# A change to a kernel

A Trainium2 kernel in raw Bass. Each change is traced through the code before it is run; then its result is given, and at the end why.

## The inputs

From the reference program:

~~~python
kernel_name = 'mk_perceiver_d1_seqx_r2_420c5b'
~~~

The reference program's inputs, by name, type and shape:

~~~text
x: float32 [8, 64, 512]
ctx_1024: float32 [8, 1601, 512]
L0_xattn_Wq: float32 [512, 512]
L0_xattn_Wk: float32 [512, 512]
L0_xattn_Wv: float32 [512, 512]
L0_xattn_gru_wih: float32 [1536, 512]
L0_xattn_gru_whh: float32 [1536, 512]
L0_xattn_gru_bih: float32 [1536]
L0_xattn_gru_bhh: float32 [1536]
L0_xattn_slot_norm_w: float32 [512]
L0_xattn_input_norm_w: float32 [512]
L0_attn_Wqkv: float32 [1536, 512]
L0_attn_bqkv: float32 [1536]
L0_attn_Wo: float32 [512, 512]
L0_attn_bo: float32 [512]
L0_ffn_router_w: float32 [512, 8]
L0_ffn_router_b: float32 [8]
L0_ffn_routed_w1: float32 [8, 512, 256]
L0_ffn_routed_w3: float32 [8, 512, 256]
L0_ffn_routed_w2: float32 [8, 256, 512]
L0_ffn_shared_w1: float32 [2, 512, 256]
L0_ffn_shared_w3: float32 [2, 512, 256]
L0_ffn_shared_w2: float32 [2, 256, 512]
~~~

## The kernel

This version passes the check below. Parts that the changes do not touch are left out, as marked.

~~~python
from contextlib import ExitStack
import concourse.bass as bass
from concourse import mybir
F32 = mybir.dt.float32
F16 = mybir.dt.float16
BF16 = mybir.dt.bfloat16
I32 = mybir.dt.int32
ALU = mybir.AluOpType
ACT = mybir.ActivationFunctionType
AX = mybir.AxisListType.X
P = 128
B, K, D, M = 8, 64, 512, 1601
DC = D // P
# ... lines 14 to 17 left out
ITERS = 3
# ... lines 19 to 21 left out
ROWS = B * K
RT = ROWS // P
WS = 128.0
# ... lines 25 to 28 left out
HC = 16
HD = D // HC
# ... lines 31 to 34 left out
NE, NS = 8, 2
HH = 2
# ... lines 37 to 72 left out
def layernorm(dve, st, src, dst, stats, mv, small, ready):
    for t in range(RT):
        n = st(dve.bn_stats(stats[:, t], src[:, t]))
    st.after(n)
    for t in range(RT):
        n = st(dve.bn_aggr(mv[:, t], stats[:, t]))
    st.after(n)
    normalise(dve, st, src, dst, mv, small, ready)
def normalise(dve, st, src, dst, mv, small, ready):
# ... lines 82 to 84 left out
    for t in range(RT):
        dve.tensor_scalar(dst[:, t], src[:, t], mv[:, t, 0:1], rstd[:, t:t + 1], ALU.subtract,
                          ALU.mult).then_inc(ready, 1)
def split_passes(lhs, rhs):
    return [(lhs(0), rhs(0)), (lhs(0), rhs(1)), (lhs(1), rhs(0))]
# ... lines 90 to 101 left out
def recurrence(nc, c, dram, slots, rows, big, e):
    cleared = []
    with ExitStack() as ctx:
# ... lines 105 to 140 left out
        rz = [scratch[:, n, 0:512] for n in range(2)]
        cand = [scratch[:, n, 512:768].rearrange("p (c k) -> p c k", c=DC) for n in range(2)]
        h_squared = cand
        chunk_sum = [scratch[:, n, 768:832] for n in range(2)]
        diff = [scratch[:, n, 0:256].rearrange("p (c k) -> p c k", c=DC) for n in range(2)]
        in_unit1 = unit[1][:].rearrange("p s d -> p (s d)")
        raw_at = [in_unit1.bitcast(F32)[:, j * DC * D:(j + 1) * DC * D].rearrange("p (c d) -> p c d", c=DC) for j in range(3)]
        wqkv_raw = [raw_at[1], raw_at[2], raw_at[0]]
        in_whhT = whhT[:].rearrange("p a c m -> p (a c m)")
        w_qk = in_whhT[:, 0:16 * D].rearrange("p (j i c d) -> p j i c d", j=2, i=2, c=DC)
        wqkv_s = [w_qk[:, 0], w_qk[:, 1], in_unit1[:, 18 * D:].rearrange("p (i c d) -> p i c d", i=2, c=DC)]
        wihT = unit[2][:].rearrange("p s d -> p (s d)")[:, 0:2 * DC * G3].rearrange("p (i c g) -> p i c g", i=2, c=DC)
        wih_raw = words(ctxT[0])[:, 0:GC * D].rearrange("p (g d) -> p g d", g=GC)
        whh_halves = ctxT[1][:].rearrange("p c m -> p (c m)").rearrange("p (s d) -> p s d", d=D)
        f32row = in_whhT[:, 16 * D:20 * D].bitcast(F32).rearrange("p (i d) -> p i d", i=2)
        xr = scratch[:].rearrange("p n w -> p (n w)").rearrange("p (t d) -> p t d", t=RT)
        h0_rows = in_whhT[:, 0:4 * 2 * D].bitcast(F32).rearrange("p (t d) -> p t d", t=RT)
        early = qa[:].rearrange("p n w -> p (n w)").bitcast(F32)
        w_in_row, bias_rows = early[:, 0:D], early[:, D:D + P]
        bias_hi = early[:, D + P:D + P + P // 2].bitcast(F16)
        vec_rows = early[0:2 * DC, D + P + P // 2:D + 2 * P + P // 2]
        w_slot, w_in = vecs[:, 0:DC], vecs[:, DC:2 * DC]
        score = [e.psum[:, 2 * n:2 * n + 2].rearrange("p a b -> p (a b)") for n in range(2)]
# ... lines 164 to 169 stand in the diff
            return score[0][:, 512 * (t % 2):512 * (t % 2) + 512]
        def raw_tile(b, t):
            return tail[:] if t == MT - 1 else unit[b % 3][:, 2 * t + 2:2 * t + 4].rearrange("p s d -> p (s d)").bitcast(F32)
        def high_half(b, t):
            return unit[b % 3][:, hi_at(t)]
        def low_half(b, t):
            return unit[b % 3][:, lo_at(t)]
        def first_of(b):
            return h0_rows[:, b // 2].rearrange("p (c n k) -> p n c k", c=DC, n=2)[:, b % 2] if b < 2 else h_next[:]
        def result(b):
            return slots[:, b // 2, :, b % 2 * K:b % 2 * K + K] if b >= 6 else diff[b % 2]
        wqk_in, wv_in, small_in, bias_in, x_in, whh_in = (sem(n) for n in ("wqk_in", "wv_in", "small_in", "bias_in", "x_in", "whh_in"))
        wih_in = [sem(f"wih_in{g}") for g in range(3)]
        consts_done, picks, zeroed = sem("consts_done"), sem("picks"), sem("zeroed")
        vecs_turned, vecs_out, bias_out = sem("vecs_turned"), sem("vecs_out"), sem("bias_out")
        qkv_hi, qkv_split = sem("qkv_hi"), sem("qkv_split")
        turned, turned_hi, turned_lo = sem("turned"), sem("turned_hi"), sem("turned_lo")
        folded, folded_f32, folded_hi, folded_lo = (sem(n) for n in ("folded", "folded_f32", "folded_hi", "folded_lo"))
        whh_hi, whh_lo = sem("whh_hi"), sem("whh_lo")
        whh_turned = [sem(f"whh_turned{g}") for g in range(2)]
        xn_ready, xT_done, h0_ready = (sem(n) for n in ("xn_ready", "xT_done", "h0_ready"))
        h0_stored = sem("h0_stored")
# ... lines 192 to 241 left out
        def _(sp):
# ... lines 243 to 250 left out
            def turn_context(b):
                n = b % 2
                if b >= 2:
                    sp.wait_ge(scored[n], ITERS * (b // 2))
                for g, (first, end) in enumerate(TURNS):
                    highs, lows = before_half(end)
                    sp.wait_ge(tile_high, b * MT + highs)
                    sp.wait_ge(tile_low, b * MT + lows)
                    sp.dma_start_transpose(ctxT[n][:, DC * first:DC * end], unit[b % 3][:, first:end].rearrange("p s d -> p (s d)"))\
                        .then_inc(tile_turned[n][g], 16)
            sp.dma_start(wqkv_raw[0], dram.Wq.rearrange("(c p) d -> p c d", p=P)).then_inc(wqk_in, 16)
            sp.dma_start(wqkv_raw[1], dram.Wk.rearrange("(c p) d -> p c d", p=P)).then_inc(wqk_in, 16)
            sp.dma_start(w_in_row, dram.input_norm_w.partition_broadcast(P)).then_inc(small_in, 16)
            sp.dma_start(xr, dram.x.rearrange("b k d -> (b k) d").rearrange("(t p) d -> p t d", p=P)).then_inc(x_in, 16)
            sp.dma_start(wqkv_raw[2], dram.Wv.rearrange("(c p) d -> p c d", p=P)).then_inc(wv_in, 16)
            def load_wih(g):
                sp.dma_start(wih_raw[:, DC * g:DC * (g + 1)], dram.gru_wih[g * D:(g + 1) * D, :]
                             .rearrange("(c p) d -> p c d", p=P)).then_inc(wih_in[g], 16)
            load_wih(0)
            sp.wait_ge(zeroed, 2)
            load_context(0)
            load_tail(0)
            load_wih(1)
# ... lines 274 to 280 stand in the diff
            sp.wait_ge(tile_low, MT)
            load_tail(1)
            for g, (first, end, highs, lows) in enumerate(((0, 16, 9, 7), (16, 2 * GC, GC, GC))):
                if g == 0:
                    sp.wait_ge(h0_stored, 16)
                    sp.wait_ge(h_lo[1], 1)
                sp.wait_ge(whh_hi, highs)
                sp.wait_ge(whh_lo, lows)
                sp.dma_start_transpose(whhT[:, first:end].rearrange("p a c m -> p (a c) m"),
                                       whh_halves[:, first:end].rearrange("p s d -> p (s d)")).then_inc(whh_turned[g], 16)
            sp.wait_ge(folded, NF)
            load_context(2)
            for g in range(2):
                sp.wait_ge(whh_turned[g], 16)
            turn_context(1)
            sp.wait_ge(tile_low, 2 * MT)
            load_tail(2)
            for b in range(2, B):
                turn_context(b)
                if b + 1 < B:
                    sp.wait_ge(updated[b % 2], ITERS * (b // 2))
                    load_context(b + 1)
                    sp.wait_ge(tile_low, (b + 1) * MT)
# ... lines 304 to 316 left out
        def _(pool):
            for at, src in ((0, dram.slot_norm_w), (DC, dram.input_norm_w)):
                pool.dma_start(vec_rows[at:at + DC, :], src.rearrange("(c p) -> c p", p=P)).then_inc(vec_in, 16)
# ... lines 320 to 328 left out
            for half in range(2):
                at = 32 * half
                for dst, src in ((0, bih[0:2 * DC]), (2 * DC, bhh[0:2 * DC]), (4 * DC, bhh[2 * DC:GC]), (5 * DC, bih[2 * DC:GC])):
                    pool.dma_start(bias_rows[at + dst:at + dst + src.shape[0], :], src).then_inc(bias_in, 16)
# ... lines 333 to 335 left out
            for part, (first, others) in enumerate(((0, (2 * DC, 32, 32 + 2 * DC)), (4 * DC, (32 + 4 * DC,)))):
                pool.tensor_copy(c.pick[:, part], one_of(first)).then_inc(picks, 1)
                for k, other in enumerate(others):
                    pool.wait_ge(picks, 4 * part + k + 1)
                    pool.tensor_tensor(c.pick[:, part], c.pick[:, part], one_of(other), ALU.add).then_inc(picks, 1)
            st = Steps(pool, pool_done)
            def norms(b):
                pool.wait_ge(rows_seeded, b + 1)
                rsqrt_on(pool, st, ssq[:], rrow[:], rtmp[:], rpoly[:], normed)
            def slot_root(n, step):
                v, y, t, u = (root[n][:, j] for j in range(4))
                pool.wait_ge(seeded[n], step)
                rsqrt_on(pool, st, v, y, t, u, rooted[n])
            norms(0)
            slot_root(0, 1)
            pool.wait_ge(folded, NF)
            pool.dma_start(unit[1][:, 18:HALVES].rearrange("p s d -> p (s d)").bitcast(F32),
                           dram.ctx[1][8 * P:12 * P, :].rearrange("(p t) d -> p (t d)", t=4)).then_inc(late_in, 16)
            slot_root(1, 1)
            norms(1)
            slot_root(0, 2)
            for r in range(1, ROUNDS):
                if r > 1:
                    slot_root(1, r)
                for name in ("w4", "w7"):
                    if name == "w7" and r + 2 < ROUNDS:
                        slot_root(0, r + 2)
                    if norms_in(r, name) is not None:
# ... lines 364 to 375 stand in the diff
            def b_row(f):
                act.wait_ge(folded, f + 1)
                act.activation(fold_dst(f, 0), fold_bank(f), ACT.Copy, scale=w_in[:, f % DC:f % DC + 1]).then_inc(folded_hi, 1)
            def turned_block(t):
                act.wait_ge(turned, t + 1)
                act.activation(wihT[:, 0, :, t * P:(t + 1) * P], turn_bank(t).rearrange("p (c g) -> p c g", c=DC), ACT.Copy,
                               scale=WS).then_inc(turned_hi, 1)
            def x_out(t):
                act.wait_ge(xT_done, t + 1)
                act.copy(h0_rows[:, t], x_bank(t)).then_inc(h0_ready, 1)
            def whh_high(a, b):
                act.wait_ge(whh_in, 16)
                for g in range(a, b):
                    if g >= 2:
                        act.wait_ge(whh_lo, g - 1)
                    act.activation(whh_halves[:, whh_hi_at(g)], whh_raw(g), ACT.Copy, scale=WS).then_inc(whh_hi, 1)
            def squared(b, first, end):
                for t in range(first, end):
                    if t == 0:
                        act.wait_ge(ctx_in[b % 3], 16 * (3 * (b // 3) + 3 - (b % 3 == 1)))
                    if b == 1 and t == 8:
                        act.wait_ge(late_in, 16)
                    if t == MT - 1:
# ... lines 399 to 403 left out
            def high_tiles(b, first, end):
                for t in range(first, end):
# ... lines 406 to 409 left out
                    act.activation(high_half(b, t), raw_tile(b, t), ACT.Copy, scale=rrow[:, t:t + 1]).then_inc(tile_high, 1)
            def slots_out(n, src):
                act.copy(hs[n][:, 0], src).then_inc(h_hi[n], 1)
                act.activation(h_squared[n], src, ACT.Square).then_inc(h_sq[n], 1)
# ... lines 414 to 425 left out
            def exponentials(n, step):
                act.wait_ge(shifted[n], step)
                act.activation(e32[n], e32[n], ACT.Exp, scale=SLOT_SCALE).then_inc(expd[n], 1)
# ... lines 429 to 431 left out
            def gates_out(n, step):
                act.wait_ge(gated[n], step)
                act.activation(rz[n], gate[n][:, 0, :], ACT.Tanh, scale=0.5 / WS).then_inc(rz_tanh[n], 1)
                act.wait_ge(cand_sum[n], step)
                act.activation(cand[n], cand[n], ACT.Tanh, scale=1.0 / WS).then_inc(cand_tanh[n], 1)
# ... lines 437 to 450 left out
            def one_round(r):
# ... lines 452 to 457 left out
                if both:
                    exponentials(0, r + 1)
                    place(r, "w0")
                    attn_high(0, r + 1)
                place(r, "w4")
                if not both:
                    act.wait_ge(updated[0], ITERS * PAIRS)
                    w_high(act, big, e.psum[:, w_bank[0]], wT_half(0, 0), 0)
                exponentials(1, r)
                place(r, "w5")
                attn_high(1, r)
                place(r, "w2")
                if not both:
                    for j in range(1, DC):
                        w_high(act, big, e.psum[:, w_bank[j]], wT_half(j, 0), j)
                if both:
                    gates_out(0, r + 1)
                    slots_on(0, r + 1)
                place(r, "w3")
                place(r, "w7")
                gates_out(1, r)
                slots_on(1, r)
# ... lines 480 to 490 stand in the diff
            squared(0, 0, 4)
            for t in range(4, 8):
                turned_block(t)
                squared(0, t, t + 1)
            for t in range(RT):
                x_out(t)
            first_slots(0)
            first_slots(1)
            for t in range(8, GC):
                turned_block(t)
                squared(0, t, t + 1)
            squared(0, MT - 1, MT)
            act.wait_ge(h0_ready, RT)
            act.dma_start(h0_d.rearrange("p t c n k -> p (t c n k)"), h0_rows.rearrange("p t d -> p (t d)")).then_inc(h0_stored, 16)
            act.wait_ge(vecs_out, 1)
            for i in range(GC):
                b_row(DC + i)
                high_tiles(0, min(2 * i, MT), min(2 * i + 2, MT))
                if i >= GC // 2:
                    whh_high(2 * i - GC, 2 * i - GC + 2)
                    squared(1, i - GC // 2, i - GC // 2 + 1)
                if i == 9:
                    exponentials(0, 1)
            act.wait_ge(h0_stored, 16)
            load_next(2)
            squared(1, 6, 8)
            attn_high(0, 1)
            squared(1, 8, MT)
            high_tiles(1, 0, 10)
            gates_out(0, 1)
            slots_on(0, 1)
            high_tiles(1, 10, MT)
            for r in range(1, ROUNDS):
                one_round(r)
# ... lines 525 to 535 stand in the diff
                                         wihT[:, 0, :, t * P:(t + 1) * P], ALU.mult, ALU.subtract).then_inc(turned_lo, 1)
            def a_row(f):
# ... lines 538 to 545 stand in the diff
                dve.wait_ge(folded_hi, f + 1)
                dve.scalar_tensor_tensor(fold_dst(f, 1), fold_bank(f), w_in[:, f % DC:f % DC + 1], fold_dst(f, 0),
                                         ALU.mult, ALU.subtract).then_inc(folded_lo, 1)
            def whh_low(a, b):
                for g in range(a, b):
                    dve.wait_ge(whh_hi, g + 1)
                    if g == GC - 1:
                        dve.wait_ge(whh_lo, g)
                    dve.scalar_tensor_tensor(whh_halves[:, whh_lo_at(g)], whh_raw(g), WS, whh_halves[:, whh_hi_at(g)],
                                             ALU.mult, ALU.subtract).then_inc(whh_lo, 1)
            def norms(b):
                dve.wait_ge(squares, (b + 1) * MT)
                st.after(st(dve.tensor_scalar(ssq[:], ssq[:], 1.0 / D, RMS_EPS, ALU.mult, ALU.add)))
                root_seed(dve, st, ssq[:], rrow[:], rows_seeded)
            def low_tiles(b, first, end):
                for t in range(first, end):
                    dve.wait_ge(tile_high, b * MT + t + 1)
                    if t == MT - 1:
                        dve.wait_ge(tile_low, b * MT + t)
                    dve.scalar_tensor_tensor(low_half(b, t), raw_tile(b, t), rrow[:, t:t + 1], high_half(b, t),
                                             ALU.mult, ALU.subtract).then_inc(tile_low, 1)
            def slots_low(n, event):
                if event > ITERS * PAIRS:
                    return
                src = h[n] if (event - 1) % ITERS else first_of(2 * ((event - 1) // ITERS) + n)
                dve.wait_ge(h_hi[n], event)
                dve.tensor_tensor(hs[n][:, 1], src, hs[n][:, 0], ALU.subtract).then_inc(h_lo[n], 1)
# ... lines 573 to 577 left out
            def seed(n, step):
                v, y = (root[n][:, j] for j in range(2))
                dve.wait_ge(sq_summed[n], step)
                st.after(st(dve.tensor_scalar(v, score[n][:, 448:512], WS * WS / D, RMS_EPS * WS * WS, ALU.mult, ALU.add)))
                root_seed(dve, st, v, y, seeded[n])
            def q_out(n, step):
# ... lines 584 to 586 left out
                st.after(st(dve.tensor_tensor(q32[n], score[n][:, 512:768].rearrange("p (c k) -> p c k", c=DC),
                                              y.unsqueeze(1).to_broadcast([P, DC, K]), ALU.mult)))
                st.after(st(dve.tensor_copy(qs[n][:, 0], q32[n])))
                dve.tensor_tensor(qs[n][:, 1], q32[n], qs[n][:, 0], ALU.subtract).then_inc(q_split[n], 1)
            def softmax_shift(n, step):
                s = score[n][:, 0:MT * K].rearrange("p (t k) -> p t k", k=K)
# ... lines 593 to 596 left out
                dve.tensor_tensor(e32[n], s, rowmax[n].unsqueeze(2).to_broadcast([P, MT, K]),
                                  ALU.subtract).then_inc(shifted[n], 1)
# ... lines 599 to 609 left out
            def softmax_low(n, step):
                dve.wait_ge(attn_hi[n], step)
                dve.wait_ge(attn_summed[n], step)
                dve.tensor_tensor(attn[n][1], e32[n], attn[n][0], ALU.subtract).then_inc(attn_lo[n], 1)
            def total_out(n, step):
                r = attn_sum[n]
                dve.wait_ge(total_done[n], step)
                st.after(st(dve.tensor_scalar(r, score[n][:, 960:1024], RMS_EPS * AS, None, ALU.add)))
                return st(dve.reciprocal(r, r))
            def update_out(n, step, inverted):
# ... lines 620 to 622 left out
                st.after(st(dve.tensor_tensor(q32[n], score[n][:, 0:256].rearrange("p (c k) -> p c k", c=DC),
                                              r.unsqueeze(1).to_broadcast([P, DC, K]), ALU.mult)))
                st.after(st(dve.tensor_copy(qs[n][:, 0], q32[n])))
                dve.tensor_tensor(qs[n][:, 1], q32[n], qs[n][:, 0], ALU.subtract).then_inc(u_split[n], 1)
# ... lines 627 to 631 left out
            def new_slots(n, step):
# ... lines 633 to 635 left out
                st.after(st(dve.tensor_tensor(diff[n], h[n], cand[n], ALU.subtract)))
# ... lines 637 to 643 left out
            def one_round(r):
# ... lines 645 to 673 left out
                place(r, "w2")
                if both:
                    candidate(0, r + 1)
                inverted = total_out(1, r)
                if not both:
                    for t in range(DONE):
                        norm_tile(dve, rows, rows_n, e, ln_small, t, big.xn_ready)
                    for j in range(DC):
                        w_low(dve, big, e.psum[:, w_bank[j]], wT_half(j, 1), wT_half(j, 0), j)
                if both:
                    new_slots(0, r + 1)
                    slots_low(0, r + 2)
                    chunk_sums(0, r + 2)
                update_out(1, r, inverted)
                if r + 2 < ROUNDS:
                    seed(0, r + 2)
                row_norms(r, "w7")
                place(r, "w3")
                place(r, "w7")
                if r + 2 < ROUNDS:
                    q_out(0, r + 2)
                candidate(1, r)
# ... lines 696 to 721 stand in the diff
            for t in range(4, 8):
                turned_block(t)
            dve.wait_ge(bias_in, 8 * 16)
            st.after(st(dve.tensor_scalar(bias_hi, bias_rows, WS, None, ALU.mult)))
            dve.tensor_copy(c.bias16[:], bias_hi).then_inc(bias_out, 1)
            dve.wait_ge(bias_out, 1)
            dve.scalar_tensor_tensor(c.bias16[32:64, :], bias_rows[32:64, :], WS, bias_hi[32:64, :], ALU.mult,
                                     ALU.subtract).then_inc(bias_out, 1)
            slots_low(0, 1)
            slots_low(1, 1)
            chunk_sums(0, 1)
            chunk_sums(1, 1)
            for t in range(8, GC):
                turned_block(t)
            norms(0)
            seed(0, 1)
            for i in range(GC):
                b_row(DC + i)
                low_tiles(0, min(2 * i, MT), min(2 * i + 2, MT))
                if i == 3:
                    q_out(0, 1)
                if i >= GC // 2:
# ... lines 744 to 755 left out
            slots_low(0, 2)
            chunk_sums(0, 2)
            low_tiles(1, 10, MT)
            seed(0, 2)
            q_out(0, 2)
            for r in range(1, ROUNDS):
                one_round(r)
        @block.tensor
        def _(pe):
            def turn(t):
                if t % DC == 0:
                    pe.wait_ge(wih_in[t // DC], 16)
                if t >= 4:
                    pe.wait_ge(turned_lo, t - 3)
                for dc in range(DC):
                    mm = pe.transpose(turn_bank(t)[:, dc * P:(dc + 1) * P], wih_raw[:, t, dc * P:(dc + 1) * P], c.ident32[:])
                mm.then_inc(turned, 1)
            def fold(f, lhs, rhs):
                if f >= 2:
                    pe.wait_ge(folded_f32 if f - 2 < DC else folded_lo, f - 1)
                n = 0
                for ec in range(DC):
                    for a, b in split_passes(lambda i: lhs(i, ec), lambda i: rhs(i, ec)):
# ... lines 779 to 789 stand in the diff
                pe.wait_ge(xn_ready, t + 1)
                if t >= 2:
                    pe.wait_ge(h0_ready, t - 1)
                for dc in range(DC):
                    mm = pe.transpose(x_bank(t)[:, dc * P:(dc + 1) * P], xr[:, t, dc * P:(dc + 1) * P], c.ident32[:])
                mm.then_inc(xT_done, 1)
            def chunks(dst, weights, operand, start):
                for o in range(len(dst)):
                    for dc in range(DC):
                        for a, b in split_passes(lambda i: weights(i, dc, o), lambda i: operand[:, i, dc]):
                            mm = pe.matmul(dst[o], a, b, start=start, stop=True, skip_group_check=True)
                            start = False
                return mm
            def slot_squares(n, step):
                pe.wait_ge(chunks_summed[n], step)
                pe.matmul(score[n][:, 448:512], c.ones32[:], chunk_sum[n], start=True, stop=True, skip_group_check=True)\
                    .then_inc(sq_summed[n], 1)
            def query(n, step):
                pe.wait_ge(h_hi[n], step)
                pe.wait_ge(h_lo[n], step)
                chunks([score[n][:, 512 + o * K:512 + (o + 1) * K] for o in range(DC)],
                       lambda i, dc, o: A[:, i, dc, o * P:(o + 1) * P], hs[n], True).then_inc(q_done[n], 1)
            def gate_cols(n, g):
# ... lines 813 to 825 left out
            def scores(n, step, first=0, end=MT):
# ... lines 827 to 829 left out
                for t in range(first, end):
# ... lines 831 to 834 left out
                    for dc in range(DC):
                        for a, q in split_passes(lambda i: ctxT[n][:, DC * (lo_at if i else hi_at)(t) + dc], lambda i: qs[n][:, i, dc]):
                            mm = pe.matmul(score[n][:, t * K:(t + 1) * K], a, q, start=(k == 0), stop=(k == 3 * DC - 1),
                                           skip_group_check=True)
                            k += 1
                if end == MT:
                    mm.then_inc(scored[n], 1)
            def update(n, step):
                b = 2 * ((step - 1) // ITERS) + n
                pe.wait_ge(attn_summed[n], step)
                pe.matmul(score[n][:, 960:1024], c.ones32[:], attn_sum[n], start=True, stop=True, skip_group_check=True)\
# ... lines 846 to 849 left out
                for dc in range(DC):
                    for t in range(MT):
                        live = TAIL if t == MT - 1 else P
                        for a, q in split_passes(lambda i: (low_half if i else high_half)(b, t)[0:live, dc * P:(dc + 1) * P],
                                                 lambda i: attn[n][i][0:live, t]):
                            mm = pe.matmul(score[n][:, dc * K:(dc + 1) * K], a, q, start=first, stop=True,
                                           skip_group_check=True)
                            first = False
                mm.then_inc(updated[n], 1)
# ... lines 859 to 879 left out
                    query(1, r)
                hidden_rz(1)
                scores(1, r)
                if both:
                    update(0, r + 1)
                    hidden_n(0)
                hidden_n(1)
                if both:
                    inputs(0, r + 1)
                else:
                    pe.wait_ge(big.x_rows, DONE)
                    for j in range(1, DC):
                        turn_rows(pe, c, e.psum[:, w_bank[j]], wqkv_in_rows[:, j], big.turned)
                update(1, r)
                if r + 2 < ROUNDS:
                    slot_squares(0, r + 2)
                    query(0, r + 2)
                inputs(1, r)
                if not both:
                    pe.wait_ge(big.turned_lo, DC)
                    for t in range(DONE):
                        pe.wait_ge(big.xn_ready, t + 1)
                        turn_rows(pe, c, e.psum[:, x_bank_of[t]], rows_n[:, t], big.x_turned)
# ... lines 903 to 914 stand in the diff
                turn(t)
            slot_squares(0, 1)
            query(0, 1)
            for i in range(GC):
                b_row(DC + i)
                if i == 9:
                    scores(0, 1)
            pe.wait_ge(folded_lo, NF)
            slot_squares(1, 1)
            query(1, 1)
            update(0, 1)
            pe.wait_ge(bias_out, 2)
            pe.wait_ge(picks, 6)
            pe.wait_ge(whh_turned[0], 16)
            biases(0, 0)
            hidden(0, 0, 7)
            pe.wait_ge(whh_turned[1], 16)
            hidden(0, 7, 8)
            hidden_n(0)
            inputs(0, 1)
            slot_squares(0, 2)
            query(0, 2)
            for r in range(1, ROUNDS):
# ... lines 938 to 947 left out
def layernorm_tiles(dve, st, rows, xn, e, small, first, end):
    for t in range(first, end):
        n = st(dve.bn_stats(e.stats[:, t], rows[:, t]))
    st.after(n)
    for t in range(first, end):
        n = st(dve.bn_aggr(e.mv[:, t], e.stats[:, t]))
# ... lines 954 to 957 left out
def norm_tile(dve, rows, xn, e, small, t, ready):
    dve.tensor_scalar(xn[:, t], rows[:, t], e.mv[:, t, 0:1], small[:, 1, t:t + 1], ALU.subtract, ALU.mult).then_inc(ready, 1)
# ... lines 960 to 962 left out
def turn_rows(pe, c, bank, src, done):
    for dc in range(DC):
        mm = pe.transpose(bank[:, dc * P:(dc + 1) * P], src[:, dc * P:(dc + 1) * P], c.ident32[:])
    mm.then_inc(done, 1)
def w_high(act, big, bank, dst, j):
    act.wait_ge(big.turned, j + 1)
    act.activation(dst, bank.rearrange("p (c g) -> p c g", c=DC), ACT.Copy, scale=WS).then_inc(big.turned_hi, 1)
def w_low(dve, big, bank, dst, high, j):
    dve.wait_ge(big.turned_hi, j + 1)
    dve.scalar_tensor_tensor(dst, bank.rearrange("p (c g) -> p c g", c=DC), WS, high, ALU.mult, ALU.subtract).then_inc(big.turned_lo, 1)
# ... lines 973 to 975 left out
def x_low(dve, big, bank, t):
    dve.wait_ge(big.x_hi, t + 1)
    dve.tensor_tensor(big.xT[:, 1, :, t * P:(t + 1) * P], bank.rearrange("p (c r) -> p c r", c=DC),
                      big.xT[:, 0, :, t * P:(t + 1) * P], ALU.subtract).then_inc(big.x_lo, 1)
def side_by_side(src, k):
    return src[:, :, 64 * k:64 * k + 64].rearrange("e c (m r) -> e m c r", r=4)
# ... lines 982 to 985 left out
def head_scores(pe, h, kT, k):
# ... lines 987 to 989 left out
    for g in range(GB):
        for hd in range(2):
            t0 = 64 * k + 8 * g + 4 * hd
            mm = pe.matmul(h.score[64 * hd:64 * hd + 64, k % 2, g * 64:(g + 1) * 64], h.q_heads[:, k % 2, 2 * g + hd, :],
                           kT[:, :, t0:t0 + 4], start=True, stop=True)
    mm.then_inc(h.scored, 1)
def head_shift(dve, h, k):
    s = h.score[:, k % 2, :].rearrange("p (g k) -> p g k", k=64)
# ... lines 998 to 1000 left out
    dve.tensor_tensor(h.e[:, k % 2], s, h.stat[:, k % 2, 0].unsqueeze(2).to_broadcast([P, GB, 64]),
                      ALU.subtract).then_inc(h.shifted, 1)
def project_qkv(nc, c, dram, slots, rows, folded, woT, big, e, h):
    with ExitStack() as ctx:
# ... lines 1005 to 1030 left out
        def fold(eng, j, s, i, ii, landed):
            eng.dma_start(folded[s][:, 4 * i + ii, :], raw[32 * ii:32 * ii + 32, j, :]).then_inc(landed, 16)
        block = ctx.enter_context(nc.Block())
        @block.sync
        def _(sp):
# ... lines 1036 to 1040 left out
            for j in range(NJ):
                s, i = divmod(j, HG)
                sp.wait_ge(proj_out, j + 1)
                for ii in range(4 if s < 2 else 2):
                    fold(sp, j, s, i, ii, moved if s < 2 else big.v_moved)
            sp.wait_ge(e.zeroed, 16)
        @block.gpsimd
        def _(pool):
            pool.memset(nothing, 0.0).then_inc(cleared, 1)
            for j in range(2 * HG, NJ):
                pool.wait_ge(proj_out, j + 1)
                for ii in range(2, 4):
                    fold(pool, j, 2, j - 2 * HG, ii, big.v_too)
        @block.scalar
        def _(act):
# ... lines 1056 to 1064 left out
            for j in range(NJ):
                act.wait_ge(projected, j + 1)
                act.activation(raw[:, j, :], bank[:, j % 4, :], ACT.Identity, bias=bias[:, j:j + 1],
                               scale=1.0 / WS).then_inc(proj_out, 1)
# ... lines 1069 to 1072 left out
                if j >= NJ - 2:
                    act.wait_ge(moved, 8 * HG * 16)
                    q_block(act, h, folded[0], j - NJ + 2)
# ... lines 1076 to 1098 left out
        def _(pe):
# ... lines 1100 to 1115 left out
            for j in range(NJ):
# ... lines 1117 to 1120 left out
                for dc in range(DC):
                    for a, b in split_passes(lambda i: wT[:, i, dc, j * P:(j + 1) * P], lambda i: xT[:, i, dc, :]):
                        mm = pe.matmul(bank[:, j % 4, :], a, b, start=(n == 0), stop=(n == 3 * DC - 1))
                        n += 1
                mm.then_inc(projected, 1)
# ... lines 1126 to 1128 left out
            for k in range(2):
                head_scores(pe, h, folded[1], k)
# ... lines 1131 to 1133 left out
def turn_tile(pe, c, e, bank, t):
    pe.wait_ge(e.x_ready, t + 1)
    for dc in range(DC):
        mm = pe.transpose(bank[:, dc * P:(dc + 1) * P], e.xn[:, t, dc], c.ident32[:])
    mm.then_inc(e.x_turned, 1)
# ... lines 1139 to 1141 left out
def tile_low(dve, e, bank, t):
    dve.wait_ge(e.x_hi, t + 1)
    dve.tensor_tensor(tile_halves(e, t)[:, 1], bank.rearrange("p (c r) -> p c r", c=DC), tile_halves(e, t)[:, 0],
                      ALU.subtract).then_inc(e.x_lo, 1)
def router_products(pe, e, t):
# ... lines 1147 to 1152 left out
    for dc in range(DC):
        mm = pe.matmul(e.route[:, at:at + NE], tile_halves(e, t)[:, 1, dc], e.rw16[:, dc, 0],
                       start=False, stop=True, skip_group_check=True)
    return mm
def head_attention(nc, c, dram, slots, rows, folded, woT, big, e_all, h):
    qT, kT, vT = folded
    with ExitStack() as ctx:
# ... lines 1160 to 1203 left out
        def _(pool):
            pool.memset(prob, 0.0).then_inc(zeroed, 1)
            st = Steps(pool, pool_done)
            for t in range(RT - 1):
# ... lines 1208 to 1211 left out
                pool.tensor_scalar(e_all.xn[:, t], rows[:, t].rearrange("p (c r) -> p c r", c=DC), e_all.mv[:, t, 0:1],
                                   rstd[:, one], ALU.subtract, ALU.mult).then_inc(e_all.x_ready, 1)
        @block.scalar
        def _(act):
# ... lines 1216 to 1234 left out
            def exponentials(k):
                act.wait_ge(shifted, k + 1)
                ek = e[:, k % 2].rearrange("p g k -> p (g k)")
                act.activation(ek, ek, ACT.Exp, scale=HEAD_SCALE).then_inc(expd, 1)
# ... lines 1239 to 1266 left out
        def _(dve):
# ... lines 1268 to 1292 left out
            def vals_low(t):
                dve.wait_ge(vals_hi, t + 1)
                dve.tensor_tensor(valsS[:, 1, :, t * P:(t + 1) * P], valsT[:, :, t * P:(t + 1) * P],
                                  valsS[:, 0, :, t * P:(t + 1) * P], ALU.subtract).then_inc(vals_lo, 1)
            def add_y(t):
                dve.wait_ge(y_done, t + 1)
                dve.wait_ge(bo_added, RT)
                dve.scalar_tensor_tensor(rows[:, t], yb[:], 1.0 / WS, rows[:, t], ALU.mult, ALU.add).then_inc(y_out, 1)
                dve.wait_ge(y_out, t + 1)
                st.after(st(dve.bn_stats(e_all.stats[:, t], rows[:, t])))
                st.after(st(dve.bn_aggr(e_all.mv[:, t], e_all.stats[:, t])))
# ... lines 1304 to 1307 left out
            for k in range(B):
# ... lines 1309 to 1313 left out
                if k == 4:
                    dve.wait_ge(e_all.r_in, 32)
                    dve.tensor_scalar(e_all.rw16[:, :, 0], e_all.rw[:], WS, None, ALU.mult).then_inc(e_all.rw_hi, 1)
                    dve.wait_ge(e_all.rw_hi, 1)
                    dve.scalar_tensor_tensor(e_all.rw16[:, :, 1], e_all.rw[:], WS, e_all.rw16[:, :, 0], ALU.mult, ALU.subtract)\
# ... lines 1319 to 1337 left out
        def _(pe):
            def turn_v(k):
# ... lines 1340 to 1342 left out
                for g in range(GB):
                    mm = pe.transpose(vb[:, g * HD:(g + 1) * HD], v_heads[:, k % 2, g, :], c.ident32[0:HD, 0:HD])
                mm.then_inc(v_turned, 1)
            def turn_probs(k):
                pe.wait_ge(prob_out, 2 * (k + 1))
                for j in range(2):
                    if k >= 1:
                        pe.wait_ge(pT_out, 2 * (k - 1) + j + 1)
                    for g in range(4):
                        mm = pe.transpose(probT[:, j, g * P:(g + 1) * P], prob[:, k % 2, 4 * j + g, :], c.ident32[:])
                    mm.then_inc(prob_turned, 1)
            def values(k):
                pe.wait_ge(v_out, k + 1)
                for j in range(2):
# ... lines 1357 to 1359 left out
                    for g in range(4):
                        mm = pe.matmul(value[0:HD, j, g * P:(g + 1) * P], v[:, k % 2, 4 * j + g, :],
                                       pT[:, k % 2, 4 * j + g, :], start=True, stop=True)
                    mm.then_inc(valued, 1)
            def project(t):
# ... lines 1365 to 1368 left out
                for dc in range(DC):
                    for a, b in split_passes(lambda i: valsS[:, i, dc, t * P:(t + 1) * P], lambda i: woT[:, i, dc, :]):
                        mm = pe.matmul(yb[:], a, b, start=(n == 0), stop=(n == 3 * DC - 1))
                        n += 1
                mm.then_inc(y_done, 1)
# ... lines 1374 to 1416 left out
def shared_high(act, e, n):
# ... lines 1418 to 1422 left out
    act.activation(high, raw, ACT.Copy, scale=WS).then_inc(e.shared_hi, 1)
def shared_low(dve, e, n):
    dve.wait_ge(e.shared_hi, n + 1)
    raw, high, low = shared_chunk(e, n)
    dve.scalar_tensor_tensor(low, raw, WS, high, ALU.mult, ALU.subtract).then_inc(e.shared_lo, 1)
def wall_high(act, e, first, end):
    for i in range(first, end):
# ... lines 1430 to 1435 left out
        act.activation(high, raw, ACT.Copy, scale=WS).then_inc(e.wall_hi, 1)
def wall_low(dve, e, first, end):
    for i in range(first, end):
        dve.wait_ge(e.wall_hi, i + 1)
        raw, high, low = routed_chunk(e, piece_at(i))
        dve.scalar_tensor_tensor(low, raw, WS, high, ALU.mult, ALU.subtract).then_inc(e.wall_lo, 1)
def raw_of(wall, n):
    return wall[:, 2 * CHUNKS * n + 3:2 * CHUNKS * (n + 1) + 3].rearrange("p s d -> p (s d)").bitcast(F32)
def experts(nc, c, dram, rows, out, e):
    with ExitStack() as ctx:
# ... lines 1446 to 1450 left out
        wall, wall_in = e.wall, e.wall_in
# ... lines 1452 to 1490 left out
        FIRST = NSB - LATE
# ... lines 1492 to 1543 left out
        def _(act):
            def tanh_of(b):
# ... lines 1546 to 1548 left out
                act.activation(th[:, b % 2], hid[:, b % 2, 0:HH * P], ACT.Tanh, scale=0.5 / WS).then_inc(tanhd, 1)
# ... lines 1550 to 1554 left out
            def y_out(k):
# ... lines 1556 to 1558 left out
                act.activation(ysb[:, k % RT], yb[:, k % RT], ACT.Copy, scale=1.0 / (WS * GS)).then_inc(y_copied, 1)
# ... lines 1560 to 1581 left out
        def _(dve):
            st = Steps(dve, dve_done)
            def gated(b):
# ... lines 1585 to 1589 left out
                dve.scalar_tensor_tensor(g32[:, b % 2], t, 0.5 * GS / (WS * WS), hid[:, b % 2, HH * P:2 * HH * P], ALU.mult, ALU.mult)\
                    .then_inc(g_done, 1)
            def turned_low(b):
                dve.wait_ge(gs_hi, b + 1)
                dve.tensor_tensor(gs[:, b % 2, 1], gTb[:, 0:HH * P].rearrange("p (h r) -> p h r", h=HH), gs[:, b % 2, 0], ALU.subtract)\
                    .then_inc(gs_lo, 1)
            def shared_sum(t, b):
                dve.wait_ge(down_done, b + 1)
                dve.scalar_tensor_tensor(rows[:, t], yb[:, t], 1.0 / (WS * GS), rows[:, t], ALU.mult, ALU.add).then_inc(shared_out, 1)
# ... lines 1599 to 1607 left out
            def choose():
# ... lines 1609 to 1611 left out
                st.after(st(dve.scalar_tensor_tensor(lg, logits[:, :, 0], 1.0 / WS, rb_row[:].unsqueeze(1).to_broadcast([P, RT, NE]),
                                                     ALU.mult, ALU.add)))
                st.after(st(dve.scalar_tensor_tensor(lg, logits[:, :, 1], 1.0 / WS, lg, ALU.mult, ALU.add)))
# ... lines 1615 to 1618 left out
                dve.tensor_tensor(col[:, 2], col[:, 1], col[:, 0], ALU.subtract).then_inc(gexp_in, 1)
# ... lines 1620 to 1624 left out
            def find_places():
# ... lines 1626 to 1635 left out
                for step, (src, dst) in enumerate(((0, 1), (1, 0), (0, 1))):
                    st.after(st(dve.tensor_tensor(right(sums[dst], 0), right(sums[src], 0), right(sums[src], 1 << step), ALU.add)))
# ... lines 1638 to 1648 left out
            def rows_low(t):
                dve.wait_ge(x16_hi, t + 1)
                dve.tensor_tensor(x16[:, t, 1].rearrange("p (c r) -> p c r", c=DC), e.xn[:, t],
                                  x16[:, t, 0].rearrange("p (c r) -> p c r", c=DC), ALU.subtract).then_inc(x16_lo, 1)
            var, rstd, tmp = (e.root[:, j, LAST:] for j in range(3))
            rsqrt(dve, st, var, rstd, tmp)
            dve.tensor_scalar(e.xn[:, LAST], rows[:, LAST].rearrange("p (c r) -> p c r", c=DC), e.mv[:, LAST, 0:1], rstd,
                              ALU.subtract, ALU.mult).then_inc(e.x_ready, 1)
# ... lines 1657 to 1680 left out
        def _(pe):
# ... lines 1682 to 1687 left out
            def up(b):
# ... lines 1689 to 1699 left out
                for dc in range(DC):
# ... lines 1701 to 1704 left out
                    for a, w in split_passes(x_half, w_half):
                        mm = pe.matmul(hid[:, b % 2], a, w, start=(n == 0), stop=(n == 3 * DC - 1))
                        n += 1
                mm.then_inc(hid_done, 1)
            def turn(b):
# ... lines 1710 to 1712 left out
                for h in range(HH):
                    mm = pe.transpose(gTb[:, h * P:(h + 1) * P], g32[:, b % 2, h * P:(h + 1) * P], c.ident32[:])
                mm.then_inc(g_turned, 1)
            def down(b):
# ... lines 1717 to 1719 left out
                if 0 <= k < RT:
                    pe.wait_ge(shared_out, 1 + max(i for i, d in enumerate(drained) if d[1] == k and RT * d[0] + k < FIRST))
# ... lines 1722 to 1726 left out
                for h in range(HH):
                    def w_half(i):
                        return shared_half(s, i, DC + h) if k < 0 else wall_half(owner_of[k], i, DC + h)
                    for a, w in split_passes(lambda i: gs[:, b % 2, i, h], w_half):
                        mm = pe.matmul(yb[:, t if k < 0 else k % RT], a, w, start=(n == 0 and (s == 0 or k >= 0 or RT + t >= FIRST)), stop=(n == 3 * HH - 1),
                                       skip_group_check=True)
                        n += 1
                mm.then_inc(down_done, 1)
            for b in range(NALL + 2):
# ... lines 1736 to 1740 left out
                if b == 1:
# ... lines 1742 to 1748 left out
                    for t in range(RT):
                        mm = pe.matmul(route[:, at + RT * NE:at + (RT + 1) * NE], c.ones32[:], both[:, t], start=False, stop=True,
                                       skip_group_check=True)
                    mm.then_inc(counted, 1)
# ... lines 1753 to 1760 left out
def perceiver_kernel(nc, x, ctx_1024, Wq, Wk, Wv, gru_wih, gru_whh, gru_bih, gru_bhh, slot_norm_w, input_norm_w,
# ... lines 1762 to 1770 left out
    with ExitStack() as ctx:
# ... lines 1772 to 1786 left out
        e.wall = sb("wall", [P, 2 * CHUNKS * NE + 3, D], F16)
        e.psum = ctx.enter_context(nc.psum_tensor("banks", [P, 8, 512], F32))
# ... lines 1789 to 1801 left out
        e.stats = sb("e_stats", [P, RT, 6], F32)
# ... lines 1803 to 1817 left out
        folded = [heads[at:at + HD, 0:HC * ROWS].rearrange("p (c t) -> p c t", c=HC) for at in (HD, 0, 2 * HD)]
# ... lines 1819 to 1821 left out
        h.score = e.psum[:, 0:2]
        h.stat = sb("t_stat", [P, 2, 2, GB], F32)
        h.q_ready, h.scored, h.largest, h.shifted = (sem("t_" + n) for n in ("q_ready", "scored", "largest", "shifted"))
        project_qkv(nc, c, dram, slots, rows, folded, e.woT, big, e, h)
        head_attention(nc, c, dram, slots, rows, folded, e.woT, big, e, h)
# ... lines 1827 to 1832 left out
def kernel(**inputs):
# ... lines 1834 to 1843 left out
    for i, (shape, dtype) in enumerate(_OUTS):
# ... lines 1845 to 1850 left out
~~~

## The check

Each version is built for the chip and then run in the instruction-level simulator with its race detector on. The run must end, and the outputs must be finite and agree with the reference within bounds. A version can fail by a data race, a semaphore race, a deadlock, NaN or inf, wrong values, a read of memory that it has not written, or a refusal by the build. The simulator fills memory that was never written with NaN and refuses most reads of bytes that still belong to an earlier tile.

## Change 1, to the kernel above

~~~diff
--- before.py
+++ after.py
@@ -164,6 +164,8 @@
         gate = [e.psum[:, 4 + 2 * n:6 + 2 * n] for n in range(2)]
         def fold_bank(f):
             return score[1][:, 512 * (f % 2):512 * (f % 2) + 512]
+        def a_bank(f):
+            return score[1 - f // 2][:, 512 * (f % 2):512 * (f % 2) + 512]
         def turn_bank(t):
             return gate[1 - t % 4 // 2][:, t % 2, :]
         def x_bank(t):
@@ -274,7 +276,7 @@
             load_wih(2)
             sp.dma_start(whh_halves[:, 2:2 * GC + 2].rearrange("p s d -> p (s d)").bitcast(F32).rearrange("p (c d) -> p c d", c=GC),
                          dram.gru_whh.rearrange("(c p) d -> p c d", p=P)).then_inc(whh_in, 16)
-            sp.wait_ge(qkv_split, 3)
+            sp.wait_ge(qkv_split, 2 * DC + 1)
             load_context(1, (0, 1))
             sp.wait_ge(turned, GC)
             turn_context(0)
@@ -364,12 +366,8 @@
                         norms(norms_in(r, name))
         @block.scalar
         def _(act):
-            def raw_high(j):
-                if j == 0:
-                    act.wait_ge(wqk_in, 32)
-                if j == 2:
-                    act.wait_ge(wv_in, 16)
-                act.activation(wqkv_s[j][:, 0], wqkv_raw[j], ACT.Copy, scale=WS).then_inc(qkv_hi, 1)
+            def raw_high(j, ec):
+                act.activation(wqkv_s[j][:, 0, ec], wqkv_raw[j][:, ec], ACT.Copy, scale=WS).then_inc(qkv_hi, 1)
             def a_row(f):
                 act.wait_ge(folded_f32, f + 1)
                 act.copy(fold_dst(f, 0), f32row[:, f % 2]).then_inc(folded_hi, 1)
@@ -480,11 +478,13 @@
                 if not both:
                     for t in range(DONE):
                         x_high(act, big, e.psum[:, x_bank_of[t]], t)
-            raw_high(0)
-            raw_high(1)
-            a_row(0)
-            raw_high(2)
-            for f in range(1, DC):
+            act.wait_ge(wqk_in, 32)
+            for ec in range(DC):
+                for j in range(2):
+                    raw_high(j, ec)
+            act.wait_ge(wv_in, 16)
+            act.activation(wqkv_s[2][:, 0], wqkv_raw[2], ACT.Copy, scale=WS).then_inc(qkv_hi, 1)
+            for f in range(DC):
                 a_row(f)
             for t in range(4):
                 turned_block(t)
@@ -525,11 +525,10 @@
         @block.vector
         def _(dve):
             st = Steps(dve, dve_done)
-            def split_raw(j):
-                src = wqkv_raw[j].rearrange("p c d -> p (c d)")
-                hi, lo = (wqkv_s[j][:, n].rearrange("p c d -> p (c d)") for n in range(2))
-                dve.wait_ge(qkv_hi, j + 1)
-                dve.scalar_tensor_tensor(lo, src, WS, hi, ALU.mult, ALU.subtract).then_inc(qkv_split, 1)
+            def split_raw(j, ec):
+                dve.wait_ge(qkv_hi, 2 * ec + j + 1)
+                dve.scalar_tensor_tensor(wqkv_s[j][:, 1, ec], wqkv_raw[j][:, ec], WS, wqkv_s[j][:, 0, ec], ALU.mult, ALU.subtract)\
+                    .then_inc(qkv_split, 1)
             def turned_block(t):
                 dve.wait_ge(turned_hi, t + 1)
                 dve.scalar_tensor_tensor(wihT[:, 1, :, t * P:(t + 1) * P], turn_bank(t).rearrange("p (c g) -> p c g", c=DC), WS,
@@ -538,8 +537,10 @@
                 dve.wait_ge(folded, f + 1)
                 if f >= 2:
                     dve.wait_ge(folded_hi, f - 1)
-                dve.scalar_tensor_tensor(f32row[:, f % 2], fold_bank(f), w_slot[:, f:f + 1], w_in_row,
+                    dve.wait_ge(folded_lo, f - 1)
+                dve.scalar_tensor_tensor(f32row[:, f % 2], a_bank(f), w_slot[:, f:f + 1], w_in_row,
                                          ALU.mult, ALU.mult).then_inc(folded_f32, 1)
+            def a_low(f):
                 dve.wait_ge(folded_hi, f + 1)
                 dve.tensor_tensor(fold_dst(f, 1), f32row[:, f % 2], fold_dst(f, 0), ALU.subtract).then_inc(folded_lo, 1)
             def b_row(f):
@@ -696,26 +697,30 @@
                 new_slots(1, r)
                 slots_low(1, r + 1)
                 chunk_sums(1, r + 1)
-            split_raw(0)
-            split_raw(1)
+            for ec in range(DC):
+                for j in range(2):
+                    split_raw(j, ec)
             dve.wait_ge(vecs_turned, 1)
             dve.tensor_scalar(vecs[:], gate[1][:, 1, 0:2 * DC], 1.0 / WS, None, ALU.mult).then_inc(vecs_out, 1)
+            dve.wait_ge(qkv_hi, 2 * DC + 1)
+            dve.scalar_tensor_tensor(wqkv_s[2][:, 1], wqkv_raw[2], WS, wqkv_s[2][:, 0], ALU.mult, ALU.subtract).then_inc(qkv_split, 1)
             dve.wait_ge(vecs_out, 1)
             dve.wait_ge(small_in, 16)
             a_row(0)
-            split_raw(2)
+            a_row(1)
+            a_low(0)
+            a_row(2)
+            a_low(1)
+            a_row(3)
+            a_low(2)
+            a_low(3)
             dve.wait_ge(x_in, 16)
-            for t in range(2):
-                st(dve.bn_stats(e.stats[:, t], xr[:, t]))
-            a_row(1)
-            for t in range(2, RT):
+            for t in range(RT):
                 n = st(dve.bn_stats(e.stats[:, t], xr[:, t]))
             st.after(n)
             for t in range(RT):
                 n = st(dve.bn_aggr(e.mv[:, t], e.stats[:, t]))
             st.after(n)
-            a_row(2)
-            a_row(3)
             for t in range(4):
                 turned_block(t)
             normalise(dve, st, xr, xr, e.mv, ln_small, xn_ready)
@@ -779,11 +784,18 @@
                         mm = pe.matmul(fold_bank(f), a, b, start=(n == 0), stop=(n == 3 * DC - 1))
                         n += 1
                 mm.then_inc(folded, 1)
-            def a_row(f):
-                fold(f, lambda i, ec: wqkv_s[0][:, i, ec, f * P:(f + 1) * P], lambda i, ec: wqkv_s[1][:, i, ec, :])
+            def a_rows():
+                for ec in range(DC):
+                    pe.wait_ge(qkv_split, 2 * (ec + 1))
+                    for f in range(DC):
+                        passes = split_passes(lambda i: wqkv_s[0][:, i, ec, f * P:(f + 1) * P], lambda i: wqkv_s[1][:, i, ec, :])
+                        for m, (a, b) in enumerate(passes):
+                            mm = pe.matmul(a_bank(f), a, b, start=(ec == 0 and m == 0), stop=(ec == DC - 1 and m == 2))
+                        if ec == DC - 1:
+                            mm.then_inc(folded, 1)
             def b_row(f):
                 g, dc = divmod(f - DC, DC)
-                pe.wait_ge(qkv_split, 3)
+                pe.wait_ge(qkv_split, 2 * DC + 1)
                 pe.wait_ge(turned_lo, DC * (g + 1))
                 fold(f, lambda i, ec: wqkv_s[2][:, i, ec, dc * P:(dc + 1) * P], lambda i, ec: wihT[:, i, ec, g * D:(g + 1) * D])
             def x_turned(t):
@@ -903,12 +915,11 @@
             pe.wait_ge(consts_done, 3)
             pe.wait_ge(vec_in, 32)
             pe.transpose(gate[1][:, 1, 0:2 * DC], vec_rows, c.ident32[0:2 * DC, 0:2 * DC]).then_inc(vecs_turned, 1)
-            pe.wait_ge(qkv_split, 2)
-            for f in range(DC):
-                a_row(f)
+            a_rows()
             pe.wait_ge(vecs_out, 1)
             for t in range(8):
                 turn(t)
+            pe.wait_ge(folded_f32, DC)
             for t in range(RT):
                 x_turned(t)
             for t in range(8, GC):
~~~

### Trace

1. Inventory, in diff order.
- `a_bank(f)`: f=0,1 give `score[1]`, PSUM banks 2,3; f=2,3 give `score[0]`, banks 0,1.
- SP: the gate of `load_context(1, (0, 1))` goes from `qkv_split` 3 to 9.
- ACT `raw_high(j, ec)`: one chunk of Q or K per instruction, its waits removed from the function.
- ACT start: `wqk_in` 32, eight chunks, `wv_in` 16, one V activation, then `a_row(0..3)`. V formerly stood after `a_row(0)`.
- DVE `split_raw(j, ec)`: chunked low halves, `qkv_split` +1 each.
- DVE `a_row` reads `a_bank`, gains a `folded_lo` wait, and loses its low half to `a_low`.
- DVE start: eight splits, vecs, V split, interleaved A rows, then all of bn_stats.
- PE `a_rows`: ec outermost over four banks; `b_row` waits for 9.
- PE start: `a_rows()`, turns, then `folded_f32` >= DC before `x_turned`.

2. Semaphore counts. ACT increments `qkv_hi` in the order (ec0,j0),(ec0,j1),(ec1,j0)..., giving 1 to 8, and V makes 9. DVE waits for `2 * ec + j + 1`: 1 first, 4 for ec=1 j=1, 8 last. `qkv_split` likewise reaches 8, then 9 with V. PE's `2 * (ec + 1)` takes 2, 4, 6, 8. SP and `b_row` wait for 9. One engine increments each semaphore, in queue order, so these numbers agree.

3. Do the chunked Q and K operands fit? `wqkv_s[j][:, 0, ec]` is [128, 512] fp16 inside `w_qk` in `whhT`, and the source is [128, 512] fp32 in `unit[1]`. Both are SBUF operands of ACT and DVE, and shapes agree. The arrival of raw Q and K is covered by ACT's `act.wait_ge(wqk_in, 32)` ahead of the first increment that DVE awaits.

4. The V instruction moved, so its bytes need numbers, in fp16 elements of `unit[1]`. `raw_at[j]` takes fp32 elements j*2048 to (j+1)*2048, hence fp16 j*4096 to (j+1)*4096. With `wqkv_raw = [raw_at[1], raw_at[2], raw_at[0]]`:
- raw Q: 4096 to 8192.
- raw K: 8192 to 12288; chunk ec starts at 8192 + 1024*ec.
- raw V: 0 to 4096.
`wqkv_s[2]` is `in_unit1[:, 18 * D:]`, starting at 9216. Its high half is 4*512 = 2048 elements, 9216 to 11264; its low half is 11264 to 13312.
So V's high half covers raw K chunk 1 (9216 to 10240) and chunk 2 (10240 to 11264). V's low half covers raw K chunk 3 (11264 to 12288).

5. Who still reads raw K when V's high half is written? Two readers exist. ACT's own `raw_high(1, ec)` precedes on ACT's queue, with no wait for its completion in between. DVE's `split_raw(1, 1)` and `split_raw(1, 2)` read `wqkv_raw[1][:, ec]` as the `scalar_tensor_tensor` input, after `qkv_hi` >= 4 and >= 6. Is there a wait on ACT for these reads? The new lines up to V's write are `act.wait_ge(wqk_in, 32)`, the eight `raw_high` calls, `act.wait_ge(wv_in, 16)`, and `act.activation(wqkv_s[2][:, 0], wqkv_raw[2], ...)`. `wv_in` is incremented only by the SP load of V, which follows nothing of DVE. No `qkv_split` wait stands on ACT.

6. What ordered this before the change? The old queue was `raw_high(0)`, `raw_high(1)`, `a_row(0)`, `raw_high(2)`. Its `a_row(0)` waits for `folded_f32` >= 1, which DVE gives after `folded` >= 1, which PE gives after `qkv_split` >= 2, so both splits were finished. The change puts V ahead of every `a_row`, and that chain is gone. The engines run independently and are ordered only through semaphores, as the Trainium skill states on its architecture page ("The Big Picture"). DVE's wait on `qkv_hi` orders ACT's earlier increment before DVE's read, not DVE's read before ACT's later write. The accesses are therefore unordered on every schedule: a write-after-read race over 2048 elements per partition. If V has arrived, ACT may overwrite K chunk 2 while DVE's low half is still to be computed.

7. V's low half over raw K chunk 3: it is written by DVE after its own `split_raw(1, 3)`, and ACT's read of that chunk is covered by `qkv_hi` >= 9. This one is ordered.

8. PSUM for the A rows. Each of banks 2, 3, 0, 1 gets `start` once, at ec=0 m=0, and `stop` at ec=3 m=2, one group per bank; 12 matmuls per f. `x_bank` is in `score[0]`, so `x_turned(0)` could overwrite A rows 2 and 3; `pe.wait_ge(folded_f32, DC)` closes that. `b_row(4)` reuses bank 2 after `folded_f32` >= 3, past a_row(0)'s read. `b_row(5)` awaits 4, past a_row(1). The turns use banks 6, 7, 4, 5, and `vecs_out` guards the vecs bank.

9. `f32row` has two slots. `a_row(2)` overwrites slot 0 after `folded_hi` >= 1 and `folded_lo` >= 1; `a_low(0)` already stands ahead of it. `a_row(3)` needs 2 and 2, and `a_low(1)` stands ahead. `folded_lo` runs 1 to 4 before the B rows, as their counts expect.

10. Deadlock? DVE's wait for `qkv_hi` 9 needs only ACT's V activation, which needs only the V load. ACT's `a_row(0)` needs `folded_f32`, which needs PE's `folded`, which needs `qkv_split` 8, given before. PE's `turn(4)` needs `turned_lo` 1, given by DVE after the A rows and statistics, with no dependence on `x_turned`. No cycle appears.

11. Weighing: one fault stands, ACT's V high-half write against DVE's reads of raw K chunks 1 and 2 in `unit[1]`. It is met in the opening of the kernel and is missing an ordering edge on any timing. Wrong values could follow from it, but the race detector should report first. The forecast is a data race.

Verdict before the run: it fails with a data race (chance of passing: 4 in 100).

### Result

The version failed with a data race.

~~~text
RaceCondition: Single-core race (core 0)
WRITE(wall) without proper synchronization with prior op READ(wall) which is DVE instruction #4, but this WRITE is only synchronized with DVE instructions through #0.
Prior Instruction I-1744 : DVE TensorScalarPtr wait:S[qkv_hi]>=4 out=[dt.float16@whhT_set+6656:[[12288, 128], [1, 512]]] in=[dt.float32@wall_set+11264:[[25344, 128], [1, 512]], 128, dt.float16@whhT_set+4608:[[12288, 128], [1, 512]]] op0=AluOpType.mult reverse0=False op1=AluOpType.subtract reverse1=False apply_transpose=False is_tensor_scalar_addr=False is_scalar_tensor_tensor=True is_tensor_tensor_scan=False negate_second_output=False  update:S[qkv_split]++1
Current Instruction I-907 : ACT Activation wait:S[wv_in]>=16 out=[dt.float16@wall_set+22528:[[50688, 128], [1, 2048]]] in=[dt.float32@wall_set+6656:[[25344, 128], [1, 2048]], 0, 128, 0] func=ActivationFunctionType.Copy  update:S[qkv_hi]++1
~~~

## Trying a fix

Steps 4 to 6 found this fault: ACT's V write, the message's I-907, meets DVE instruction #4, I-1744, the split of K chunk 1 awaiting `qkv_hi` 4. ACT must also outwait chunk 2's split, the sixth `qkv_split` increment; chunk 3 lies outside that write.

~~~diff
--- before.py
+++ after.py
@@ -484,4 +484,5 @@
                     raw_high(j, ec)
             act.wait_ge(wv_in, 16)
+            act.wait_ge(qkv_split, 6)
             act.activation(wqkv_s[2][:, 0], wqkv_raw[2], ACT.Copy, scale=WS).then_inc(qkv_hi, 1)
             for f in range(DC):
~~~

The wait puts DVE's reads of K chunks 1 and 2 before ACT's V write. Splits one to six need only `qkv_hi` up to 6, which ACT has issued by then, so no cycle arises. Increments 7 and 8 are uncounted but follow the counted ones on DVE. The remaining risk is a second fault in the regrouped PSUM rows or in left-out lines that the early stop hid; steps 7 to 10 make that unlikely. Chance of passing: 88 in 100.

The patched version failed with a data race.

~~~text
RaceCondition: Single-core race (core 0)
WRITE(wall) without proper synchronization with prior op READ(wall) which is DVE instruction #8, but this WRITE is only synchronized with DVE instructions through #6.
Prior Instruction I-1753 : DVE TensorScalarPtr wait:S[qkv_hi]>=8 out=[dt.float16@whhT_set+7680:[[12288, 128], [1, 512]]] in=[dt.float32@wall_set+12288:[[25344, 128], [1, 512]], 128, dt.float16@whhT_set+5632:[[12288, 128], [1, 512]]] op0=AluOpType.mult reverse0=False op1=AluOpType.subtract reverse1=False apply_transpose=False is_tensor_scalar_addr=False is_scalar_tensor_tensor=True is_tensor_tensor_scan=False negate_second_output=False  update:S[qkv_split]++1
[cut]
~~~

### A second try, on top of the first

The first fault is gone and another that it hid shows; the first patch stopped at chunk 2. DVE instruction #8, I-1753, is `split_raw(1, 3)`: it reads K chunk 3 at `wall` fp32 12288, fp16 elements 11264 to 12288 of `unit[1]`. The writer's line is cut, but V's low half, 11264 to 13312, fits. DVE writes it after `dve.wait_ge(qkv_hi, 2 * DC + 1)`. ACT's ninth increment follows `act.wait_ge(qkv_split, 6)`, so it carries DVE only through #6, as the message says. Step 7 relied on DVE's program order, which the check does not accept; the change removed the chain through `a_row(0)`. DVE must see its eighth split finish. A wait in front of its own write supplies this and lets ACT's V activation still start after six.

~~~diff
--- before.py
+++ after.py
@@ -704,4 +704,5 @@
             dve.wait_ge(vecs_turned, 1)
             dve.tensor_scalar(vecs[:], gate[1][:, 1, 0:2 * DC], 1.0 / WS, None, ALU.mult).then_inc(vecs_out, 1)
+            dve.wait_ge(qkv_split, 2 * DC)
             dve.wait_ge(qkv_hi, 2 * DC + 1)
             dve.scalar_tensor_tensor(wqkv_s[2][:, 1], wqkv_raw[2], WS, wqkv_s[2][:, 0], ALU.mult, ALU.subtract).then_inc(qkv_split, 1)
~~~

The eight increments belong to DVE instructions already issued, so the wait can be met and puts I-1753 before V's low write. The ninth increment comes after the wait, so the count is safe. ACT's own reads of K chunks 1 and 2 are covered by its wait for six. Both `f32row` slots are guarded by `folded_hi` and `folded_lo`, and `x_turned` by `folded_f32`. A further same-engine reuse in left-out lines remains the risk. Chance of passing: 88 in 100.

The patched version passed the check.

The run confirms that eight finished splits before V's low write satisfy the check; the patched version was not run on a chip. Together the waits cure both reported faults. They give up a V activation free of DVE's splits and add a wait for DVE's own completions. Another place to mend is the ACT wait: raised to `2 * DC`, it would reach DVE through `qkv_hi`. The second wait alone was not tried.

## Why change 1 failed

The engines run independently and only semaphores order them, as the Trainium skill states ("The Big Picture"). A wait on `qkv_hi` does not order DVE's read before ACT's later write.

Before the change, `raw_high(2)` stood behind `a_row(0)`, whose chain through `folded_f32` and `folded` led back to PE's `pe.wait_ge(qkv_split, 2)`. ACT thus knew both splits finished, and its third `qkv_hi` increment passed that on to DVE's V split.

The second report adds a rule: the check also wants a wait that covers the read, or an explicit drain, between a read and a later overwrite on DVE's queue, and a count passes on only the completions that it covers.

On a chip the first fault is exposed too: if V lands before DVE catches up, the low halves of K are computed from overwritten words. How often that timing occurs was not run. Whether the second is met there was not shown.

The trace in hindsight. The forecast of a data race was right. Steps 4 to 6 decided it. Chunk 2 is not named in the first message but lies under the same write. Step 7 called V's low half over raw K chunk 3 ordered, by DVE's queue and by ACT's count; the second run shows that the check did not accept the queue order, so step 11's "one fault stands" was too few. Step 8 is too wide in one place: `x_turned(0)` writes only bank 0, which holds A row 2, while A row 3 in bank 1 is met by `x_turned(1)`; the wait for `folded_f32` >= DC covers both. The patched version passes with two added waits, which settles the checks of steps 8 to 10 for the simulator: the four PSUM banks, `f32row` and the absence of a deadlock.

To carry over. When an instruction is moved ahead of one that waited on another engine, list what that wait implied through the whole semaphore chain, for later instructions of both engines. Then compute whether the moved write's view, or that of a write which follows it, overlaps bytes still read under another name and dtype, on the same engine too.
